# A change to a kernel

A Trainium2 kernel in raw Bass. Each change is traced through the code before it is run; then its result is given, and at the end why.

## The inputs

From the reference program:

~~~python
kernel_name = 'mk_decoder_postln_d1_seqx_r8_f940e2'
~~~

The reference program's inputs, by name, type and shape:

~~~text
x: float32 [16, 128, 256]
fside_S2_0: float32 [128]
ctx_2048: float32 [16, 128, 256]
L0_attn_wq: float32 [256, 256]
L0_attn_wk: float32 [256, 256]
L0_attn_wv: float32 [256, 256]
L0_attn_wo: float32 [256, 256]
L0_attn_fq1_w: float32 [16, 16]
L0_attn_fq1_b: float32 [16]
L0_attn_fq2_w: float32 [16, 16]
L0_attn_fq2_b: float32 [16]
L0_attn_fk1_w: float32 [16, 16]
L0_attn_fk1_b: float32 [16]
L0_attn_fk2_w: float32 [16, 16]
L0_attn_fk2_b: float32 [16]
L0_attn_norm_w: float32 [16]
L0_xattn_k: float32 [16, 256]
L0_ffn_gate_W_packed: int32 [2048, 128]
L0_ffn_gate_scales: float32 [2048, 8]
L0_ffn_up_W_packed: int32 [2048, 128]
L0_ffn_up_scales: float32 [2048, 8]
L0_ffn_down_W_packed: int32 [256, 1024]
L0_ffn_down_scales: float32 [256, 64]
~~~

## The kernel

This version passes the check below. Parts that the changes do not touch are left out, as marked.

~~~python
import concourse.bass as bass
from concourse import mybir
from contextlib import ExitStack
F32 = mybir.dt.float32
F32R = mybir.dt.float32r
I32 = mybir.dt.int32
F16 = mybir.dt.float16
ALU = mybir.AluOpType
ACT = mybir.ActivationFunctionType
AX = mybir.AxisListType
P = 128
B, S, D = 16, 128, 256
H, DK = 16, 16
NB = 4
G = B // NB
T = NB * S
KT = D // P
HT = 8
CH, CI = 16, 8
F = 2048
NT = F // P
# ... lines 22 to 24 left out
NU_S = KT * NB
# ... lines 26 to 28 left out
def count(eng, sem, per_group, g, k):
    value = per_group * g + k
    if isinstance(value, int) and value <= 0:
        return
    eng.wait_ge(sem, value)
def nothing(*_):
    pass
def decoder_layer(nc, x, xT, ctx, ctxT, wq, wk, wvT, woT, fT, bias, skip, toep,
# ... lines 37 to 40 left out
    xT_v = xT.rearrange("(k p) t -> p k t", p=P)
    ctxT_v = ctxT.rearrange("(k p) t -> p k t", p=P)
    with ExitStack() as stack:
        def sb(name, shape, dt=F32):
            return stack.enter_context(nc.sbuf_tensor(name, shape, dt))
        def sem(name):
            return stack.enter_context(nc.semaphore(name))
        fold_hi = sb("fold_hi", [P, 4, KT, D], F32R)
        fold_lo = sb("fold_lo", [P, 4, KT, D], F32R)
# ... lines 50 to 64 left out
        with ExitStack() as early:
            def sbe(name, shape, dt=F32):
                return early.enter_context(nc.sbuf_tensor(name, shape, dt))
            wv_sb = sbe("wv_sb", [P, KT, D])
            xT_sb = sbe("xT_sb", [P, KT, T])
# ... lines 70 to 73 left out
        xT_hi = sb("xT_hi", [P, KT, T], F32R)
        x_sb = sb("x_sb", [P, NB, D])
        ctxT_sb = sb("ctxT_sb", [P, KT, T])
        res_sb = ctxT_sb[:].rearrange("p k (b t) -> p (k b t)", b=NB).rearrange("p (b f) -> p b f", f=D)
        gate_q = sb("gate_q", [P, 2, T])
# ... lines 79 to 81 left out
        qT_sb = sb("qT_sb", [P, KT, T])
        rms_sb = x1T_sb = qT_sb
        kT_sb = sb("kT_sb", [P, KT, T])
# ... lines 85 to 93 left out
        x2_sb = sb("x2_sb", [P, NB, D])
        qbd = sb("qbd", [P, 4, T])
# ... lines 96 to 98 left out
        front_ps = stack.enter_context(nc.psum_tensor("front_bank", [P, 4, T], F32))
        psum = [None] * 4 + [stack.enter_context(nc.psum_tensor(f"bank{i}", [P, T], F32)) for i in range(4, 8)]
        fb = [front_ps[:, i, :] for i in range(4)]
        def o_part(mt):
            return front_ps[:, :, 256 + mt * S:256 + (mt + 1) * S]
        def factor_part(mt):
            return front_ps[:, :, mt * S:(mt + 1) * S]
        def by_seq(tile, mt):
# ... lines 107 to 112 stand in the diff
        ld_fold, ld_wo, ld_factors, ld_small, ld_xT, ld_x, ld_ctxT, ld_ctx, stored = sems(
            "ld_fold", "ld_wo", "ld_factors", "ld_small", "ld_xT", "ld_x", "ld_ctxT", "ld_ctx", "stored")
        ld_w = sems("ld_w_even", "ld_w_odd")
        ld_toep = sems(*[f"ld_toep{i}" for i in range(NTOEP)])
        fold_mm, proj_mm, v_mm, s_mm, o_mm, ms_mm, rT_mm, wo_mm, x1T_mm = sems(
            "fold_mm", "proj_mm", "v_mm", "s_mm", "o_mm", "ms_mm", "rT_mm", "wo_mm", "x1T_mm")
        y_mm, cT_mm, skip_mm, x2T_mm, gate_mm, up_mm, down_mm = sems(
            "y_mm", "cT_mm", "skip_mm", "x2T_mm", "gate_mm", "up_mm", "down_mm")
        foldhi_ready, foldlo_ready, wvhi_ready, wvlo_ready, xhi_ready, xlo_ready = sems(
            "foldhi_ready", "foldlo_ready", "wvhi_ready", "wvlo_ready", "xhi_ready", "xlo_ready")
        q2_ready, v_ready, sq_ready, wide_ready, rT_ready, x1T_ready = sems(
            "q2_ready", "v_ready", "sq_ready", "wide_ready", "rT_ready", "x1T_ready")
        x2hi_ready, gelu_ready, ihi_ready, whi_ready = sems(
            "x2hi_ready", "gelu_ready", "ihi_ready", "whi_ready")
        dve_const, bd_ready, qk_ready, sm_ready, on_ready, z_ready, conv_ready = sems(
            "dve_const", "bd_ready", "qk_ready", "sm_ready", "on_ready", "z_ready", "conv_ready")
        ms_ready, newton_step, rms_ready, half_ready, sk_ready, x2lo_ready, inter_ready, ilo_ready = sems(
            "ms_ready", "newton_step", "rms_ready", "half_ready", "sk_ready", "x2lo_ready", "inter_ready", "ilo_ready")
        shifted, masked, deq_ready, wlo_ready = sems("shifted", "masked", "deq_ready", "wlo_ready")
        y_ready, st_ready, mv_ready, ve_ready, ln_ready = (
            sems(*[f"{n}{i}" for i in (1, 2, 3)]) for n in ("y_ready", "st_ready", "mv_ready", "ve_ready", "ln_ready"))
# ... lines 134 to 144 left out
        x2T_hi = sb("x2T_hi", [P, 2, T], F32R)
# ... lines 146 to 170 left out
        slots[9] = [("norm", 0), pause, ("x1T", 0)]
# ... lines 172 to 174 left out
        last_slots = [[] for _ in range(NT)]
# ... lines 176 to 181 left out
        last_slots[13], last_slots[14], last_slots[15] = join[0:3], join[3:6], [("norm2", 0)]
        def stages(g, s, third):
            now = (last_slots if g == G - 1 else slots)[s]
            cut = ((0, 0, 0, 0), (0, 1, 1, 1), (0, 1, 2, 2), (0, 1, 2, 3), (0, 1, 2, 4), (0, 1, 3, 5))[len(now)]
# ... lines 186 to 192 stand in the diff
        def is_last(g):
            return g == G - 1
# ... lines 195 to 201 stand in the diff
                for _ in range(times):
                    for n in pieces:
                        unpack(n)
                        break
            def run(g, stages):
                for name, k in stages:
                    if name in front:
                        front[name](g, k)
            def slot(prev, g, s, times=(0, 0, 0)):
                for i, part in enumerate((gate, up, down)):
                    beside(times[i])
                    part(prev, s)
                    if g is not None:
                        run(g, stages(g, s, i))
            beside(START)
            turn(None, None, 0, lambda pair: beside(1))
            for s in range(NT):
                for stage in slots[s]:
# ... lines 220 to 226 stand in the diff
                turn(g - 2, g - 1, g)
                for s in range(NT):
                    slot(g - 1, g, s)
            turn(G - 2, G - 1, None)
            for s in range(NT):
                slot(G - 1, None, s)
            finish()
        def spread_waits(eng, g, u):
            mt, b = u // NB, u % NB
            count(eng, qk_ready, 4, g, 2 * mt + 1)
            if u >= 4:
                count(eng, s_mm, NU_S, g, u - 3)
            elif u < 2:
                count(eng, y_mm, 16, g, 0)
                count(eng, conv_ready, 16, g, 0)
            return mt, b
        block = stack.enter_context(nc.Block())
        @block.sync
# ... lines 245 to 254 stand in the diff
                else:
                    count(sp, stored, 16, g, -16)
                sp.dma_start(ctxT_sb[:], ctxT_v[:, :, bass.ds(tok, T)]).then_inc(ld_ctxT, 16)
                count(sp, x2_ready, NB, g, 0)
                sp.dma_start(x_sb[:], x_v[:, bass.ds(seq, NB), :]).then_inc(ld_x, 16)
                sp.dma_start(ctx_sb[:], ctx_v[:, bass.ds(seq, NB), :]).then_inc(ld_ctx, 16)
            sp.dma_start(raw_wq, wq.rearrange("(k p) n -> p k n", p=P)).then_inc(ld_fold, 16)
            sp.dma_start(raw_wk, wk.rearrange("(k p) n -> p k n", p=P)).then_inc(ld_fold, 16)
            load_xT(0, 0)
            def fetch(u):
                m, c = units[u]
                codes, scales = packed[m]
                sp.dma_start(raw_w[:, u % 2, :], codes[:, c * QC:(c + 1) * QC]).then_inc(ld_w[u % 2], 16)
                src = scales[:, c * QC:(c + 1) * QC].unsqueeze(1).broadcast_to([HT, P // HT, QC])
                sp.dma_start(raw_s[:, u % 2, :], src).then_inc(ld_w[u % 2], 16)
            fetch(0)
# ... lines 271 to 276 stand in the diff
                fetch(u)
            with sp.Fori(2, G) as g:
                load(g)
            for j in range(2):
                sp.wait_ge(res_ready, NB * (G - 1) + 2 * j + 2)
                pair = slice(2 * j, 2 * j + 2)
                at = (G - 1) * NB + 2 * j
                sp.dma_start(out_v[:, at:at + 2, :], res_sb[:, pair]).then_inc(last_stored, 16)
            sp.wait_ge(stored, 16 * (G - 1))
            sp.wait_ge(last_stored, 32)
        @block.gpsimd
        def _(pool):
# ... lines 289 to 295 left out
            masks = ((head_one, HT, DK), (skip_mat, CH, CI))
# ... lines 297 to 313 left out
            def spread(g, u):
                mt, b = spread_waits(pool, g, u)
                nc.gpsimd.tensor_tensor(q_two[:, u % 4, 0:2],
                                        qT_sb[:, mt, b * S:(b + 1) * S].unsqueeze(1).broadcast_to([P, 2, S]),
                                        half_sel[:].unsqueeze(2).broadcast_to([P, 2, S]),
                                        ALU.mult).then_inc(spread_ready[1], 1)
            def score(g, u):
                if u + 2 < NU_S and u % 2:
                    spread(g, u + 2)
            def norm(g, _):
# ... lines 324 to 338 left out
            def products(g, h):
# ... lines 340 to 344 left out
                for kt in range(KT):
# ... lines 346 to 349 left out
                    nc.gpsimd.tensor_tensor(pairs(kv_sb, h % 2)[:, kt], v_i, c_j, ALU.mult).then_inc(kv_ready, 1)
            def turn(done, prev, g, beside=nothing):
                if prev is not None and not is_last(prev):
                    rstd(prev, 1)
                if g is not None:
                    for pair in range(4):
                        beside(pair)
                    spread(g, 1)
                if done is not None:
                    rstd(done, 2)
                    at = done * NB if isinstance(done, int) else pool.snap(done * NB)
                    count(pool, res_ready, NB, done, NB)
                    pool.dma_start(out_v[:, bass.ds(at, NB), :], res_sb).then_inc(stored, 16)
# ... lines 363 to 367 left out
        def _(act):
            def split_x(g):
                for kt in range(KT):
                    count(act, ld_xT, 16, g, 16)
                    nc.scalar.activation(xT_hi[:, kt, :], xT_sb[:, kt, :], ACT.Copy)\
                        .then_inc(xhi_ready, 1)
# ... lines 374 to 378 left out
            for i in range(4):
                if i == 2:
                    split_x(0)
                act.wait_ge(fold_mm, i + 1)
# ... lines 383 to 385 left out
            nc.scalar.activation(wv_hi[:], wv_sb[:], ACT.Copy).then_inc(wvhi_ready, 1)
            act.wait_ge(filled, 6)
            act.wait_ge(bd_ready, 1)
            def unpack(step):
                n = step - 1
                if 0 <= n < NU:
                    m, c = units[n]
                    act.wait_ge(deq_ready, n + 1)
                    nc.scalar.activation(ffn_hi[:, m, :, c * QC:(c + 1) * QC], weight[:, n % 2], ACT.Copy)\
                        .then_inc(whi_ready, 1)
            def proj(g, p):
                is_q = p % 4 == 0
                count(act, proj_mm, 8, g, p + 1)
# ... lines 399 to 405 stand in the diff
                count(act, v_mm, 2, g, j + 1)
# ... lines 407 to 413 stand in the diff
                    last = nc.scalar.activation(q_two[:, u % 4, k], qT_sb[:, mt, b * S:(b + 1) * S],
                                                ACT.Copy, scale=half_sel[:, k:k + 1])
                last.then_inc(spread_ready[0], 1)
            def score(g, u):
# ... lines 418 to 423 stand in the diff
                nc.scalar.activation(by_seq(rms_sb, mt), o_part(mt), ACT.Square).then_inc(sq_ready, 1)
            def wide(g, _):
                count(act, ms_mm, 2, g, 2)
                count(act, rms_ready, 1, g, 1)
                nc.scalar.activation(rms_sb[:].rearrange("p k (n e) -> p (k n) e", e=DK),
                                     inv_rms[:].unsqueeze(2).broadcast_to([P, NB * H, DK]), ACT.Copy)\
                    .then_inc(wide_ready, 1)
            def factor(g, _):
                count(act, rT_mm, 2, g, 2)
                for mt in range(KT):
                    nc.scalar.activation(by_seq(fac_sb, mt), factor_part(mt), ACT.Copy).then_inc(rT_ready, 1)
            def x1T(g, _):
                for j in range(KT):
                    count(act, x1T_mm, 2, g, j + 1)
                    nc.scalar.activation(x1T_sb[:, j, :], fb[2 + j][:, :], ACT.Copy).then_inc(x1T_ready, 1)
# ... lines 439 to 443 left out
                act.dma_start(toep_sb[:, h % NTOEP, :], toep[h]).then_inc(ld_toep[h % NTOEP], 16)
            def conv(g, h):
                if h + NTOEP - 1 < CH:
                    load_filter(g, h + NTOEP - 1)
# ... lines 448 to 456 stand in the diff
                        beside(p // 2)
# ... lines 458 to 466 stand in the diff
                count(act, gate_mm, NT, g, n + 1)
                if n >= 2:
                    count(act, down_mm, NT, g, n - 1)
                nc.scalar.activation(inter[:, n % 2, :], gate_ps[:, :], ACT.Gelu_apprx_tanh).then_inc(gelu_ready, 1)
            def inner_hi(g, n):
                count(act, inter_ready, NT, g, n + 1)
                if n >= 2:
                    count(act, down_mm, NT, g, n - 1)
                nc.scalar.activation(inter_hi[:, n % 2, :], inter[:, n % 2, :], ACT.Copy).then_inc(ihi_ready, 1)
            schedule(act, turn, {"score": score, "squares": squares, "wide": wide, "factor": factor, "x1T": x1T,
                                 "norm": norm, "conv": conv},
                     gelu, inner_hi, nothing, unpack, nothing)
        @block.vector
        def _(dve):
            def split_x(g):
                for kt in range(KT):
                    count(dve, xhi_ready, 2, g, kt + 1)
                    nc.vector.tensor_tensor(xT_lo[:, kt, :], xT_sb[:, kt, :],
                                            xT_hi[:, kt, :].bitcast(F32), ALU.subtract).then_inc(xlo_ready, 1)
# ... lines 486 to 496 left out
            nc.vector.tensor_scalar(b_small[:, 5:6], b_small[:, 1:2], DK ** -0.5, None, ALU.mult).then_inc(bd_ready, 1)
            dve.wait_ge(ld_wo, 32)
            nc.vector.tensor_scalar(wo_sb[:], wo_sb[:], b_small[:, 4:5], None, ALU.mult).then_inc(dve_const, 1)
            for i in range(4):
# ... lines 501 to 503 left out
                nc.vector.tensor_tensor(fold_lo[:, i].rearrange("p k n -> p (k n)"), fb[i][:, :],
                                        fold_hi[:, i].rearrange("p k n -> p (k n)").bitcast(F32), ALU.subtract)\
                    .then_inc(foldlo_ready, 1)
# ... lines 507 to 534 left out
            def proj(g, p):
                mt, is_q = p // 4, p % 4 == 1
                count(dve, proj_mm, 8, g, p + 1)
                count(dve, q2_ready, 4, g, p // 2 + 1)
                if is_q:
# ... lines 540 to 546 stand in the diff
                if u == NU_S:
                    return
                count(dve, s_mm, NU_S, g, u + 1)
                count(dve, o_mm, NU_S, g, u)
                nc.vector.tensor_tensor(sc_sb.rearrange("p (r k) c -> p r k c", k=2),
# ... lines 552 to 557 stand in the diff
                    count(dve, wide_ready, 1, g, 0)
                nc.vector.tensor_scalar(mean_sq[:], fb[0][:, 0:NB * H], 1.0 / DK, RMS_EPS, ALU.mult, ALU.add)\
                    .then_inc(ms_ready, 1)
                count(dve, ms_ready, 1, g, 1)
# ... lines 562 to 575 left out
            def factor(g, _):
# ... lines 577 to 597 left out
            def normalise(g, ln, tile, into):
                for b in range(NB):
                    if b % 2 == 0:
                        count(dve, rstd_ready[ln], 2, g, b // 2 + 1)
                    nc.vector.tensor_scalar(into[:, b, :], tile[:, b, :], mv[:, ln, b, 0:1], ve[:, ln, b:b + 1],
                                            ALU.subtract, ALU.mult).then_inc(ln_ready[ln], 1)
            def outproj(g, j):
# ... lines 605 to 607 left out
                nc.vector.tensor_tensor(both, fb[j][:, :], both, ALU.add).then_inc(y_ready[0], 1)
                count(dve, y_ready[0], 2, g, j + 1)
                stats(g, 0, x_sb, j)
            def norm(g, _):
# ... lines 612 to 615 left out
            def conv_sum(g, h):
                count(dve, y_mm, 16, g, h + 1)
                count(dve, ld_ctxT, 16, g, 16)
                if h >= 2:
                    count(dve, conv_ready, 16, g, h - 1)
                for lt in range(KT):
                    c_i = channels(ctxT_sb, lt, h).unsqueeze(2).broadcast_to([P, NB, CI, CI])
                    last = nc.vector.tensor_tensor(pairs(z_sb, h % 2)[:, lt],
                                                   fb[h % 2][:, :].rearrange("p (k b j i) -> p k b j i", k=KT, b=NB, i=CI)[:, lt],
                                                   c_i, ALU.mult)
                last.then_inc(z_ready, 1)
                count(dve, z_ready, 16, g, h + 1)
                nc.vector.tensor_reduce(conv_sb[:, :, :, h * CI:(h + 1) * CI], pairs(z_sb, h % 2), AX.X, ALU.add)\
                    .then_inc(conv_ready, 1)
            def pair_of(tile, j):
                return tile[:, 2 * j:2 * j + 2].rearrange("p b f -> p (b f)")
            def gated_skip(g, j):
                count(dve, skip_mm, 2, g, j + 1)
                nc.vector.tensor_tensor(pair_of(ctx_sb, j), skip_bank(g, j)[:, :], pair_of(ctx_sb, j), ALU.mult)\
                    .then_inc(sk_ready, 1)
            def add_conv(g, j):
                count(dve, cT_mm, 2, g, j + 1)
                nc.vector.tensor_tensor(pair_of(x_sb, j), fb[2 + j][:, :], pair_of(x_sb, j), ALU.add)\
                    .then_inc(half_ready, 1)
            def add_skip(g, j):
                count(dve, half_ready, 2, g, j + 1)
                count(dve, sk_ready, 2, g, j + 1)
                nc.vector.tensor_tensor(pair_of(x_sb, j), pair_of(x_sb, j), pair_of(ctx_sb, j), ALU.add)\
                    .then_inc(y_ready[1], 1)
# ... lines 645 to 647 left out
            def x2_rest(g, j):
                add_skip(g, j)
                count(dve, y_ready[1], 2, g, j + 1)
                stats(g, 1, x_sb, j)
            def join(g, k):
# ... lines 653 to 660 left out
                elif k == 3:
                    x2_rest(g, 0)
                elif k == 4:
                    add_skip(g, 1)
                else:
                    count(dve, y_ready[1], 2, g, 2)
                    stats(g, 1, x_sb, 1)
            def norm2(g, _):
                normalise(g, 1, x_sb, x2_of(g))
            def total(done):
                count(dve, down_mm, NT, done, NT)
                for j in range(2):
                    nc.vector.tensor_tensor(res_sb[:, 2 * j:2 * j + 2].rearrange("p b f -> p (b f)"), down_ps[j][:, :],
                                            x2_of(done)[:, 2 * j:2 * j + 2].rearrange("p b f -> p (b f)"), ALU.add)\
                        .then_inc(y_ready[2], 1)
            def turn(done, prev, g, beside=nothing):
# ... lines 677 to 682 stand in the diff
                    if not isinstance(g, int) or g:
                        split_x(g)
                if done is not None:
                    total(done)
                if prev is not None:
                    x2_half(prev, 0)
                    x2_rest(prev, 0)
                if g is not None:
                    proj(g, 1)
                    beside(0)
                if prev is not None:
                    x2_half(prev, 1)
                if g is not None:
                    proj(g, 3)
                    beside(1)
                if prev is not None:
                    x2_rest(prev, 1)
                if g is not None:
                    proj(g, 5)
                    beside(2)
                if prev is not None:
                    if done is not None:
                        count(dve, y_ready[2], 2, done, 2)
                    normalise(prev, 1, x_sb, x2_sb)
                if g is not None:
                    proj(g, 7)
                    beside(3)
                if done is not None:
                    count(dve, y_ready[2], 2, done, 2)
                    stats(done, 2, res_sb, 0)
                    stats(done, 2, res_sb, 1)
                if prev is not None:
                    split_x2(prev)
                if done is not None:
                    normalise(done, 2, res_sb, res_sb)
            def split_x2(g):
                for w in range(2):
# ... lines 720 to 725 stand in the diff
                count(dve, y_ready[2], 2, done, 2)
                stats(done, 2, res_sb, 0)
                stats(done, 2, res_sb, 1)
                normalise(done, 2, res_sb, res_sb)
            def split(g, n):
                count(dve, ihi_ready, NT, g, n + 1)
                if n >= 2:
                    count(dve, down_mm, NT, g, n - 1)
                nc.vector.tensor_tensor(inter_lo[:, n % 2, :], inter[:, n % 2, :], inter_hi[:, n % 2, :].bitcast(F32),
                                        ALU.subtract).then_inc(ilo_ready, 1)
            def inner(g, n):
                count(dve, up_mm, NT, g, n + 1)
                count(dve, gelu_ready, NT, g, n + 1)
                nc.vector.tensor_tensor(inter[:, n % 2, :], up_ps[:, :], inter[:, n % 2, :], ALU.mult).then_inc(inter_ready, 1)
            def finish():
                g = G - 1
                dve.wait_ge(stored, 16 * g)
                for j in range(2):
                    pair = slice(2 * j, 2 * j + 2)
                    dve.wait_ge(last_mm, j + 1)
                    nc.vector.tensor_tensor(res_sb[:, pair].rearrange("p b f -> p (b f)"), down_ps[j][:, :],
                                            x2_of(g)[:, pair].rearrange("p b f -> p (b f)"), ALU.add)\
                        .then_inc(y_ready[2], 1)
                    dve.wait_ge(y_ready[2], 2 * g + j + 1)
                    for b in (2 * j, 2 * j + 1):
                        nc.vector.bn_stats(st[:, 2, b, :], res_sb[:, b, :]).then_inc(st_ready[2], 1)
                for j in range(2):
                    pair = slice(2 * j, 2 * j + 2)
# ... lines 754 to 756 left out
                    dve.wait_ge(mv_ready[2], NB * g + 2 * j + 2)
                    nc.vector.tensor_scalar(ve[:, 2, pair], mv[:, 2, pair, 1], LN_EPS, None, ALU.add)\
                        .then_inc(ve_ready[2], 1)
                for b in range(NB):
# ... lines 761 to 767 stand in the diff
            pe.wait_ge(ld_fold, 32)
            for i in range(4):
                pe.wait_ge(dve_const, i + 1)
                raw = raw_wq if i < 2 else raw_wk
                for kt in range(KT):
                    for mt in range(KT):
                        at = kt * D + mt * P
                        last = nc.tensor.matmul(fb[i][:, at:at + P], raw[:, mt, kt * P:(kt + 1) * P], f_bd[:, i, :],
                                                start=True, stop=True)
                last.then_inc(fold_mm, 1)
            pe.wait_ge(ld_wo, 32)
            pe.wait_ge(dve_const, 8)
# ... lines 780 to 786 stand in the diff
                nc.tensor.matmul(ps, w_lo, x_hi, start=False, stop=False, skip_group_check=True)
# ... lines 788 to 818 stand in the diff
            def score(g, u):
                if u:
                    v = u - 1
                    mt, b = v // NB, v % NB
                    if v == 0:
                        count(pe, v_ready, 2, g, 2)
                    count(pe, sm_ready, NU_S, g, v + 1)
                    for odd in range(2):
                        for pair in range(4):
                            last = nc.tensor.matmul(
                                front_ps[32 * pair:32 * pair + 32, b, 256 + mt * S:256 + (mt + 1) * S],
                                v_sb[:, b, 4 * mt + pair, DK * odd:DK * odd + 2 * DK],
                                sc_sb[:, 2 * pair + odd, :], start=odd == 0, stop=odd == 1)
                    last.then_inc(o_mm, 1)
                if u < NU_S:
                    mt, b = u // NB, u % NB
                    if u == 0:
                        count(pe, qk_ready, 4, g, 4)
                        count(pe, v_ready, 2, g, 2)
                    count(pe, spread_ready[u % 2], NU_S // 2, g, u // 2 + 1)
                    for r in range(4):
                        rows = slice(32 * r, 32 * r + 32)
                        last = nc.tensor.matmul(front_ps[:, r, 0:2 * P].rearrange("p (k c) -> p k c", c=P),
                                                kT_sb[rows, mt, b * S:(b + 1) * S], q_two[rows, u % 4, 0:2],
                                                start=True, stop=True)
                    last.then_inc(s_mm, 1)
                keep_busy(g, 8 if u < NU_S else 4)
            def sums(g, mt):
                count(pe, sq_ready, 2, g, 2)
                for b in range(NB):
                    at = b * H + mt * HT
# ... lines 850 to 857 stand in the diff
                for mt in range(KT):
                    for b in range(NB):
# ... lines 860 to 866 stand in the diff
                    for kt in range(KT):
                        last = nc.tensor.matmul(fb[j][:, (b % 2) * D:(b % 2 + 1) * D],
# ... lines 869 to 876 stand in the diff
                    for j in range(KT):
                        last = nc.tensor.transpose(fb[2 + j][:, b * S:(b + 1) * S], x_sb[:, b, j * P:(j + 1) * P],
                                                   ident[:])
                        if b == NB - 1:
# ... lines 881 to 886 stand in the diff
                    count(pe, z_ready, 16, g, h - 1)
                n = NB * CI * CI
                diag, off = toep_sb[:, h % NTOEP, 0:P], toep_sb[:, h % NTOEP, P:2 * P]
                kv = kv_sb[:, h % 2, :]
                nc.tensor.matmul(fb[h % 2][:, 0:n], diag, kv[:, 0:n], start=True, stop=True)
                nc.tensor.matmul(fb[h % 2][:, n:2 * n], off, kv[:, 0:n], start=True, stop=False)
                count(pe, kv_ready, 32, g, 2 * h + 2)
                nc.tensor.matmul(fb[h % 2][:, n:2 * n], diag, kv[:, n:2 * n], start=False, stop=True).then_inc(y_mm, 1)
# ... lines 895 to 901 stand in the diff
            def conv_back(g):
                count(pe, conv_ready, 16, g, 16)
                for j in range(2):
                    for b in (2 * j, 2 * j + 1):
                        for lt in range(KT):
                            at = (b % 2) * D + lt * P
                            last = nc.tensor.transpose(fb[2 + j][:, at:at + P], conv_sb[:, lt, b, :], ident[:])
                    last.then_inc(cT_mm, 1)
            def join(g, k):
                if k == 0:
                    skips(g)
                elif k == 1:
                    conv_back(g)
            def x2T(g):
# ... lines 916 to 921 stand in the diff
                    count(pe, x2_ready, NB, g, b + 1)
                    for w in range(2):
                        last = nc.tensor.transpose(x2T_ps[w][:, b * S:(b + 1) * S], x2_of(g)[:, b, w::2], ident[:])
                        if b == NB - 1:
                            last.then_inc(x2T_mm, 1)
            def turn(done, prev, g, beside=nothing):
# ... lines 928 to 933 stand in the diff
                if prev is not None:
                    skips(prev)
                    conv_back(prev)
                if g is not None:
                    for p in range(8):
                        proj(g, p)
                    vproj(g, 0)
                if prev is not None:
                    x2T(prev)
                if g is not None:
                    vproj(g, 1)
            def weights_ready(g, n, m):
                if isinstance(g, int) and g == 0 and n % 2 == 0:
                    pe.wait_ge(wlo_ready, 3 * (n // 2) + m)
            def down(g, n, pair_done=None):
# ... lines 949 to 951 left out
                cols = slice(n // 2 * D, (n // 2 + 1) * D)
                for b in range(NB):
                    toks = slice(b * S, (b + 1) * S)
                    last = split_mm(down_ps[b // 2][:, (b % 2) * D:(b % 2 + 1) * D],
# ... lines 956 to 958 left out
                    if pair_done is not None and b % 2:
                        last.then_inc(pair_done, 1)
                if pair_done is None:
                    last.then_inc(down_mm, 1)
            def times_x2(g, n, m, ps, free, done):
# ... lines 964 to 966 left out
                cols = slice(n * P, (n + 1) * P)
                for w in range(2):
# ... lines 969 to 971 left out
                    last = split_mm(ps[:, :], ffn_hi[:, m, w, cols], ffn_lo[:, m, w, cols],
                                    x2T_hi[:, w, :], x2T_lo[:, w, :], w == 0, w == 1)
                last.then_inc(done, 1)
# ... lines 975 to 1028 left out
~~~

## The check

Each version is built for the chip and then run in the instruction-level simulator with its race detector on. The run must end, and the outputs must be finite and agree with the reference within bounds. A version can fail by a data race, a semaphore race, a deadlock, NaN or inf, wrong values, a read of memory that it has not written, or a refusal by the build. The simulator fills memory that was never written with NaN and refuses most reads of bytes that still belong to an earlier tile.

## Change 1, to the kernel above

~~~diff
--- before.py
+++ after.py
@@ -107,6 +107,7 @@
             return tile[:, mt, :].rearrange("p (b t) -> p b t", t=S)
         gate_ps, up_ps = psum[4], psum[5]
         down_ps = psum[6:8]
+        ffn_banks = psum[4:8]
         skip_ps = x2T_ps = psum[4:6]
         def sems(*names):
             return [sem(n) for n in names]
@@ -186,7 +187,7 @@
             return now[cut[third]:cut[third + 1]]
         def with_piece(name, k):
             return name in ("rms", "wide", "factor", "norm") or name == "score" and k < NU_S
-        SECOND = [(0, 1, 0) if 3 <= s <= 9 else (0, 0, 0) for s in range(NT)]
+        SECOND = [(0, 1, 0) if 1 <= s <= 9 else (0, 0, 0) for s in range(NT)]
         START = 1
         FIRST = START + 4 + sum(with_piece(*stage) for slot in slots for stage in slot)
         UNITS_FIRST = FIRST + 2
@@ -195,7 +196,15 @@
         def x2_of(g):
             return x_sb if is_last(g) else x2_sb
         def skip_bank(g, j):
-            return fb[j] if is_last(g) else skip_ps[j]
+            return fb[j] if is_last(g) or g == 0 else skip_ps[j]
+        def ahead(g):
+            return g == 1
+        def proj_bank(g, p):
+            if not ahead(g):
+                return fb[p % 2]
+            return ffn_banks[p] if p < 4 else fb[p - 4]
+        def v_bank(g, j):
+            return fb[j] if ahead(g) else fb[2 + j]
         def schedule(eng, turn, front, gate, up, down, unpack, finish):
             pieces = iter(range(NU + 2))
             def beside(times=1):
@@ -220,7 +229,7 @@
                     run(0, [stage])
                     if with_piece(*stage):
                         beside()
-            turn(None, 0, 1, lambda pair: beside(pair // 2))
+            turn(None, 0, 1)
             for s in range(NT):
                 slot(0, 1, s, SECOND[s])
             for g in range(2, G):
@@ -245,10 +254,12 @@
         def _(sp):
             def load_xT(g, tok):
                 count(sp, v_mm, 2, g, 0)
+                if not isinstance(g, int):
+                    count(sp, proj_mm, 8, g, 0)
                 sp.dma_start(xT_sb[:], xT_v[:, :, bass.ds(tok, T)]).then_inc(ld_xT, 16)
             def load(g):
                 tok, seq = (g * T, g * NB) if isinstance(g, int) else (sp.snap(g * T), sp.snap(g * NB))
-                if not isinstance(g, int) or g:
+                if not isinstance(g, int):
                     load_xT(g, tok)
                 if isinstance(g, int):
                     sp.wait_ge(*((z_ready, 16 * g) if g else (fold_mm, 4)))
@@ -271,6 +282,8 @@
             fetch(1)
             load(0)
             for u in range(2, len(units)):
+                if u == START + 4 + NU_S // 2:
+                    load_xT(1, T)
                 if u == UNITS_FIRST:
                     load(1)
                 sp.wait_ge(deq_ready, u - 1)
@@ -399,7 +412,7 @@
                 count(act, qk_ready, 4, g, p // 2 - 1)
                 if p < 4:
                     count(act, cT_mm, 2, g, 0)
-                nc.scalar.activation(gate_q[:, (p // 2) % 2, :], fb[0][:, :], ACT.Identity,
+                nc.scalar.activation(gate_q[:, (p // 2) % 2, :], proj_bank(g, p)[:, :], ACT.Identity,
                                      scale=DK ** -0.5 if is_q else 1.0,
                                      bias=b_small[:, 5:6] if is_q else b_small[:, 3:4]).then_inc(q2_ready, 1)
             def vproj(g, j):
@@ -407,7 +420,7 @@
                 count(act, o_mm, NU_S, g, 0)
                 nc.scalar.activation(
                     v_sb[:, 2 * j:2 * j + 2].rearrange("p b t (w e) -> p (b t) w e", e=DK)[:, :, 0:3:2, :],
-                    fb[2 + j][:, :].rearrange("p (n w e) -> p n w e", w=2, e=DK), ACT.Copy).then_inc(v_ready, 1)
+                    v_bank(g, j)[:, :].rearrange("p (n w e) -> p n w e", w=2, e=DK), ACT.Copy).then_inc(v_ready, 1)
             def spread(g, u):
                 mt, b = spread_waits(act, g, u)
                 for k in range(2):
@@ -418,6 +431,10 @@
                 if u + 2 < NU_S and u % 2 == 0:
                     spread(g, u + 2)
             def squares(g, mt):
+                spread_done_and_square(g, mt)
+                if mt == KT - 1 and ahead(g + 1):
+                    split_x(g + 1)
+            def spread_done_and_square(g, mt):
                 count(act, o_mm, NU_S, g, NU_S)
                 count(act, spread_ready[0], NU_S // 2, g, 2 * mt + 2)
                 count(act, spread_ready[1], NU_S // 2, g, 2 * mt + 2)
@@ -448,9 +465,24 @@
             def norm(g, _):
                 for h in range(NTOEP - 1):
                     load_filter(g, h)
+                if ahead(g + 1):
+                    vproj(g + 1, 0)
+                    vproj(g + 1, 1)
+            def round_x2(g):
+                for w in range(2):
+                    count(act, x2T_mm, 2, g, w + 1)
+                    nc.scalar.activation(x2T_hi[:, w, :], x2T_ps[w][:, :], ACT.Copy).then_inc(x2hi_ready, 1)
             def turn(done, prev, g, beside=nothing):
+                if g is not None and ahead(g):
+                    proj(g, 0)
+                    proj(g, 2)
+                    round_x2(prev)
+                    proj(g, 4)
+                    proj(g, 6)
+                    spread(g, 0)
+                    return
                 if g is not None:
-                    if not isinstance(g, int) or g:
+                    if g:
                         split_x(g)
                     for p in range(0, 8, 2):
                         proj(g, p)
@@ -458,9 +490,7 @@
                     spread(g, 0)
                     vproj(g, 0)
                 if prev is not None:
-                    for w in range(2):
-                        count(act, x2T_mm, 2, prev, w + 1)
-                        nc.scalar.activation(x2T_hi[:, w, :], x2T_ps[w][:, :], ACT.Copy).then_inc(x2hi_ready, 1)
+                    round_x2(prev)
                 if g is not None:
                     vproj(g, 1)
             def gelu(g, n):
@@ -540,7 +570,7 @@
                     count(dve, on_ready, 2, g, 0)
                 else:
                     count(dve, skip_mm, 2, g, 0)
-                nc.vector.scalar_tensor_tensor((qT_sb if is_q else kT_sb)[:, mt, :], fb[1][:, :],
+                nc.vector.scalar_tensor_tensor((qT_sb if is_q else kT_sb)[:, mt, :], proj_bank(g, p)[:, :],
                                                b_small[:, 0:1] if is_q else b_small[:, 2:3],
                                                gate_q[:, (p // 2) % 2, :], ALU.add, ALU.mult).then_inc(qk_ready, 1)
             def score(g, u):
@@ -552,6 +582,9 @@
                                         front_ps[:, :, 0:2 * P].rearrange("p r (k c) -> p r k c", c=P),
                                         causal[:].unsqueeze(1).unsqueeze(1).broadcast_to([P, 4, 2, P]), ALU.mult)\
                     .then_inc(sm_ready, 1)
+            def squares(g, mt):
+                if mt == KT - 1 and ahead(g + 1):
+                    split_x(g + 1)
             def rms(g, _):
                 count(dve, ms_mm, 2, g, 2)
                 if not isinstance(g, int) or g:
@@ -677,6 +710,9 @@
                 if prev is not None and is_last(prev):
                     last_turn(done, prev)
                     return
+                if g is not None and ahead(g):
+                    second_turn(prev, g)
+                    return
                 if prev is not None:
                     conv_sum(prev, CH - 1)
                 if g is not None:
@@ -720,6 +756,20 @@
                     count(dve, x2hi_ready, 2, g, w + 1)
                     nc.vector.tensor_tensor(x2T_lo[:, w, :], x2T_ps[w][:, :], x2T_hi[:, w, :].bitcast(F32),
                                             ALU.subtract).then_inc(x2lo_ready, 1)
+            def second_turn(prev, g):
+                conv_sum(prev, CH - 1)
+                gated_skip(prev, 0)
+                gated_skip(prev, 1)
+                add_conv(prev, 0)
+                x2_rest(prev, 0)
+                add_conv(prev, 1)
+                x2_rest(prev, 1)
+                proj(g, 1)
+                normalise(prev, 1, x_sb, x2_sb)
+                proj(g, 3)
+                split_x2(prev)
+                proj(g, 5)
+                proj(g, 7)
             def last_turn(done, prev):
                 split_x2(prev)
                 total(done)
@@ -761,7 +811,7 @@
                     dve.wait_ge(rstd_ready[2], 2 * g + b // 2 + 1)
                     nc.vector.tensor_scalar(res_sb[:, b, :], res_sb[:, b, :], mv[:, 2, b, 0:1], ve[:, 2, b:b + 1],
                                             ALU.subtract, ALU.mult).then_inc(res_ready, 1)
-            schedule(dve, turn, {"score": score, "rms": rms, "factor": factor, "outproj": outproj, "norm": norm,
+            schedule(dve, turn, {"score": score, "squares": squares, "rms": rms, "factor": factor, "outproj": outproj, "norm": norm,
                                  "conv": conv, "join": join, "norm2": norm2}, nothing, inner, split, unpack, finish)
         @block.tensor
         def _(pe):
@@ -780,7 +830,8 @@
             def keep_busy(g, times):
                 if isinstance(g, int) and g == 0:
                     for _ in range(times):
-                        nc.tensor.matmul(down_ps[1][:, :], fold_hi[:, 0, 0, 0:P], xT_hi[:, 0, :],
+                        nc.tensor.matmul(down_ps[1][:, :], fold_hi[:, 0, 0, 0:P],
+                                         fold_hi[:, 0].rearrange("p k n -> p (k n)"),
                                          start=True, stop=True, skip_group_check=True)
             def split_mm(ps, w_hi, w_lo, x_hi, x_lo, start, stop):
                 nc.tensor.matmul(ps, w_hi, x_lo, start=start, stop=False, skip_group_check=True)
@@ -788,31 +839,40 @@
                 return nc.tensor.matmul(ps, w_hi, x_hi, start=False, stop=stop, skip_group_check=True)
             def proj(g, p):
                 mt, is_k, first = p // 4, p % 4 // 2, p % 2
-                if p == 0:
-                    count(pe, z_ready, 16, g, 0)
-                if isinstance(g, int) and g == 0:
-                    pe.wait_ge(foldlo_ready, 2 if p < 2 else 4)
-                if first:
-                    count(pe, qk_ready, 4, g, p // 2)
+                if ahead(g):
+                    if p in (4, 5):
+                        pe.wait_ge(sk_ready, 2 * (g - 1) + p - 3)
+                    elif p > 5:
+                        pe.wait_ge(half_ready, 2 * (g - 1) + p - 5)
                 else:
-                    count(pe, q2_ready, 4, g, p // 2)
+                    if p == 0:
+                        count(pe, sk_ready, 2, g, 0)
+                        count(pe, z_ready, 16, g, 0)
+                    if g == 0:
+                        pe.wait_ge(foldlo_ready, 2 if p < 2 else 4)
+                    if first:
+                        count(pe, qk_ready, 4, g, p // 2)
+                    else:
+                        count(pe, q2_ready, 4, g, p // 2)
                 i = 2 * is_k + (0 if first else 1)
                 cols = slice(mt * P, (mt + 1) * P)
                 for kt in range(KT):
                     if p == 0:
                         count(pe, xlo_ready, 2, g, kt + 1)
-                    last = split_mm(fb[first][:, :], fold_hi[:, i, kt, cols], fold_lo[:, i, kt, cols],
+                    last = split_mm(proj_bank(g, p)[:, :], fold_hi[:, i, kt, cols], fold_lo[:, i, kt, cols],
                                     xT_hi[:, kt, :], xT_lo[:, kt, :], kt == 0, kt == KT - 1)
                 last.then_inc(proj_mm, 1)
             def vproj(g, j):
-                if j == 0:
+                if ahead(g):
+                    pe.wait_ge(y_ready[0], 2 * (g - 1) + j + 1)
+                elif j == 0:
                     count(pe, half_ready, 2, g, 0)
                     if isinstance(g, int) and g == 0:
                         pe.wait_ge(wvlo_ready, 1)
                 for b in (2 * j, 2 * j + 1):
                     for kt in range(KT):
                         toks = slice(b * S, (b + 1) * S)
-                        last = split_mm(fb[2 + j][:, (b % 2) * D:(b % 2 + 1) * D], xT_hi[:, kt, toks],
+                        last = split_mm(v_bank(g, j)[:, (b % 2) * D:(b % 2 + 1) * D], xT_hi[:, kt, toks],
                                         xT_lo[:, kt, toks], wv_hi[:, kt, :], wv_lo[:, kt, :],
                                         kt == 0, kt == KT - 1)
                 last.then_inc(v_mm, 1)
@@ -850,8 +910,9 @@
                     last = nc.tensor.matmul(fb[0][:, at:at + HT], rms_sb[:, mt, b * S:(b + 1) * S], head_sel[:],
                                             start=True, stop=True)
                 last.then_inc(ms_mm, 1)
-                if mt == KT - 1:
-                    keep_busy(g, 15)
+                if mt == KT - 1 and ahead(g + 1):
+                    for p in range(3):
+                        proj(g + 1, p)
             def factor(g, _):
                 count(pe, wide_ready, 1, g, 1)
                 wide = rms_sb[:].rearrange("p k t -> p (k t)")
@@ -860,7 +921,9 @@
                         at = b * D + mt * P
                         last = nc.tensor.transpose(front_ps[:, b, mt * S:(mt + 1) * S], wide[:, at:at + P], ident[:])
                     last.then_inc(rT_mm, 1)
-                keep_busy(g, 8)
+                if ahead(g + 1):
+                    proj(g + 1, 3)
+                keep_busy(g, 3)
             def outproj(g, j):
                 count(pe, on_ready, 2, g, 2)
                 for b in (2 * j, 2 * j + 1):
@@ -869,8 +932,9 @@
                                                 o_sb[:, kt, b * S:(b + 1) * S], wo_sb[:, kt, :],
                                                 start=kt == 0, stop=kt == KT - 1)
                 last.then_inc(wo_mm, 1)
-                if j:
-                    keep_busy(g, 10)
+                if j and ahead(g + 1):
+                    vproj(g + 1, 0)
+                    vproj(g + 1, 1)
             def x1T(g, _):
                 for b in range(NB):
                     count(pe, x1_ready, NB, g, b + 1)
@@ -881,6 +945,8 @@
                             last.then_inc(x1T_mm, 1)
                 keep_busy(g, 4)
             def conv(g, h):
+                if ahead(g + 1) and h < 2:
+                    pe.wait_ge(v_ready, 2 * g + h + 3)
                 count(pe, ld_toep[h % NTOEP], 16 * CH // NTOEP, g, 16 * (h // NTOEP + 1))
                 count(pe, kv_ready, 32, g, 2 * h + 1)
                 if h >= 2:
@@ -895,7 +961,7 @@
             def skips(g):
                 for j in range(2):
                     count(pe, prod_ready, 2, g, j + 1)
-                    if is_last(g):
+                    if is_last(g) or ahead(g + 1):
                         pe.wait_ge(z_ready, 16 * g + CH - 1 + j)
                     nc.tensor.matmul(skip_bank(g, j)[:, :], skip_mat[:].rearrange("p h i -> p (h i)"), prod_sb[:, j, :],
                                      start=True, stop=True).then_inc(skip_mm, 1)
@@ -916,6 +982,9 @@
                 if is_last(g):
                     pe.wait_ge(gelu_ready, NT * g)
                     pe.wait_ge(inter_ready, NT * g)
+                elif g == 0:
+                    pe.wait_ge(q2_ready, 5)
+                    pe.wait_ge(qk_ready, 5)
                 else:
                     count(pe, sk_ready, 2, g, 2)
                 for b in range(NB):
@@ -928,6 +997,13 @@
                 if prev is not None and is_last(prev):
                     x2T(prev)
                     down(done, NT - 1)
+                    return
+                if g is not None and ahead(g):
+                    skips(prev)
+                    conv_back(prev)
+                    for p in range(4, 8):
+                        proj(g, p)
+                    x2T(prev)
                     return
                 if done is not None:
                     down(done, NT - 1)
~~~

### Trace

1. Hunks in order.
   - `ffn_banks = psum[4:8]` names four banks.
   - `SECOND` gives pieces at slots 1–9, and `turn(None, 0, 1)` loses its besides.
   - `skip_bank` sends group 0 to `fb[j]`. `ahead`, `proj_bank` and `v_bank` move group 1's projections to banks 4–7, then `fb[0..3]`, and v to `fb[0..1]`.
   - SP: `load_xT(1, T)` moves into the fetch loop, with a `proj_mm` wait for non-integer g.
   - ACT: `proj`, `vproj`, `squares`, `norm`, `round_x2` and `turn` follow the new banks.
   - DVE: `proj`, new `squares`, `second_turn`, schedule entry.
   - PE: `keep_busy` takes a new moving operand. `proj` and `vproj` get new waits. `sums`, `factor` and `outproj` issue group 1 work. `conv`, `skips`, `x2T` and `turn` change.

2. Piece count. With 8 scores plus `rms`, `wide`, `factor` and `norm`, `FIRST` = 1 + 4 + 12 = 17 if each stage occurs once in the partly hidden slot list. Before: 17 + 2 from the turn + 7 = 26. After: 17 + 0 + 9 = 26. The total is preserved. SP fetches units up to `UNITS_FIRST - 1` before `load(1)` blocks on `z_ready`, which matches the 17 pieces run before the turn. No starvation.

3. The early load. `START + 4 + NU_S // 2` = 9. At u = 9, `load_xT(1, T)` waits `v_mm` ≥ 2, meaning group 0's vproj matmuls are done. Those consumed both splits of `xT_sb`, so nothing still reads it. `v_mm` does not depend on fetches past unit 9. For g ≥ 2, group 1's vproj now runs before its proj 4–7; the added `proj_mm` ≥ 8g wait covers the SP loop. Closed.

4. Can `split_x(1)` overwrite `xT_hi` while group 0 reads it? ACT runs it after `count(act, o_mm, NU_S, g, NU_S)`, i.e. `o_mm` ≥ 8, later on PE than proj and vproj of group 0. The other reader on PE was `keep_busy`, which now streams `fold_hi[:, 0]`. The new operand is 2 × 256 = 512 columns of F32R, matching a 512-column bank, and is written before PE passes `foldlo_ready` in proj. DVE's `xT_lo` waits `xhi_ready` ≥ 3, 4, so the same order holds. Closed.

5. v banks. PE `vproj(1, j)` after `outproj(0, 1)` waits `y_ready[0]` ≥ 1, then 2, which DVE raises after reading `fb[j]`. ACT reads `fb[j]` in `norm` and raises `v_ready` to 3 and 4. PE `conv(0, 0)` and `conv(0, 1)` wait `2*g + h + 3` = 3 and 4 before overwriting. `v_sb` is rewritten after `o_mm` ≥ 8. Closed.

6. The turn. `skips(0)` writes `fb[0]` and `fb[1]` after `z_ready` ≥ 15 and 16; conv h = 14 used `fb[0]` and h = 15 used `fb[1]`, and DVE's z product read each. Proj p = 4, 5 wait `sk_ready` ≥ 1, 2; p = 6, 7 wait `half_ready` ≥ 1, 2. DVE's `second_turn` raises all four without needing group 1. `x2T(0)` into banks 4 and 5 waits `q2_ready` ≥ 5 and `qk_ready` ≥ 5: the reads of proj 0 and proj 1. ACT does proj 0, proj 2, `round_x2`; the latter needs `x2_ready` from DVE `normalise`, which follows DVE proj 1, which needs only `q2_ready` 5. DVE proj 3 precedes `split_x2`. No cycle appears.

7. Life of the four pulled-ahead results. In `sums(0, 1)` PE issues p = 0, 1, 2 into `psum[4]`, `psum[5]`, `psum[6]`. In `factor(0)` it issues p = 3 into `ffn_banks[3]` = `psum[7]`. Does anything write those banks before the readers? `keep_busy` writes `down_ps[1][:, :]`, and `down_ps = psum[6:8]`, so `down_ps[1]` is `psum[7]`. The two names denote one bank.

8. Where `keep_busy` remains. It runs in `score` (before `sums`, so harmless), in `factor` and in `x1T`. `sums` and `outproj` lost theirs. In `factor`:
   `if ahead(g + 1):` / `proj(g + 1, 3)` / `keep_busy(g, 3)`.
   With g = 0, `ahead(1)` is true and `isinstance(g, int) and g == 0` is true. So three matmuls with `start=True, stop=True` over all 512 columns follow proj 3 into the same bank. `x1T(0)` adds four more. The Trainium skill's PSUM page says a first matmul of a group clears the bits over the bank and overwrites, so the projection is replaced, not added to.

9. Could proj 3 be consumed earlier? Its reader is DVE `proj(1, 3)`: `nc.vector.scalar_tensor_tensor(... kT_sb)[:, mt, :], proj_bank(g, p)[:, :]`, with mt = 0 and `is_q` false. It occurs in `second_turn`, after `conv_sum(0, 15)`, which waits `y_mm` ≥ 16. PE issues that matmul after `factor` and `x1T`, and the Trainium skill's TensorE page says matmuls start and complete in program order. So the read always comes after the seven fillers: an ordered read, not a race, and of written finite bytes.

10. Effect. `kT_sb[:, 0, :]` for group 1 becomes (fold_hi product + bias) × `gate_q`, with the product formed from query fold weights and unrelated to x. The mt = 0 half of the heads, 8 of 16, get keys with one gated factor wrong for four of the sixteen sequences. Scores in units 0–3 of group 1 are wrong, and these flow through the attention output, the normalisation and `outproj`. The gap is finite, not a rounding difference. The rms norm that follows can hide a uniform scale but not a changed mix of values.

11. Remaining banks. `psum[6]` (p = 2) is not touched by `keep_busy`. Group 0's `down` reuses banks 6 and 7 only after the gate and up work; the printed DVE order puts proj 3 ahead of `split_x2`, though the `down` and `times_x2` wait lines are left out. No earlier stop was found.

12. Weighing. The waits around the moved banks close where printed, and no cycle or unordered pair appeared. The overwrite of `psum[7]` is certain on every schedule, because both writers share PE's order and the reader comes after both. The run is expected to end with finite but wrong outputs for sequences 4–7.

Verdict before the run: it gives wrong values (chance of passing: 4 in 100).

### Result

The version deadlocked.

~~~text
DeadlockException: Deadlock detected!
simulate(): machine quiescent with 7 timeline(s) still parked — deadlock:
  Core 0: PE waits for DVE, DVE waits for PE.
  The program has branches, so an instruction said to be still to come may never run.
  Core 0: PE is stuck at I-4410 (EventSemaphore, just before kernel.py:837): sk_ready (Sem158) is 3 and must be >= 4. DVE I-2184 (TensorTensor, kernel.py:667) would add 1, but comes 2 instructions after I-2181, where DVE is stuck; 4 more instructions would add to it.
  Core 0: DVE is stuck at I-2181 (EventSemaphore, just before kernel.py:573): proj_mm (Sem116) is 16 and must be >= 18. PE I-4418 (Matmult, kernel.py:839) would add 1, but comes 7 instructions after I-4410, where PE is stuck; 15 more instructions would add to it.
  Core 0: ACT is stuck at I-863 (EventSemaphore, just before kernel.py:415): proj_mm (Sem116) is 16 and must be >= 17. PE I-4418 (Matmult, kernel.py:839) would add 1, but comes 7 instructions after I-4410, where PE is stuck; 15 more instructions would add to it.
  Core 0: SP is stuck at I-157 (DMACopy, kernel.py:268): stored (Sem108) is 0 and must be >= 16. PL I-357 (DMACopy, kernel.py:375) would add 16, but comes 6 instructions after I-345, where PL is stuck; 2 more instructions would add to it.
  Core 0: PL is stuck at I-345 (TensorTensor, kernel.py:325): ve_ready2 (Sem176) is 2 and must be >= 3. DVE I-2202 (TensorScalarPtr, kernel.py:626) would add 1, but comes 14 instructions after I-2181, where DVE is stuck; 5 more instructions would add to it.
~~~

## Trying a fix

PE waits in `proj(2, 0)` for `sk_ready` ≥ 2·2 = 4 and has 3. Groups 0 and 1 raise it twice each. In DVE's ordinary `turn`, group 1's second increment lies in `x2_half(prev, 1)`, after `proj(g, 1)`. That call needs `proj_mm` ≥ 8·2 + 2 = 18; it is 16, because PE has not issued `proj(2, 0)`. The change's `count(pe, sk_ready, 2, g, 0)` closes this circle. The wait protects nothing here: only group 0 and the last group put skips in `fb`. Group 1 takes the `ahead` branch with its own waits, and groups 2 and 3 follow skips in `skip_ps`. A repair drops it and keeps `z_ready`. Steps 7 and 8 found a separate fault, fillers over `psum[7]`; `proj(1, 3)` must follow the last filler, in `x1T`.

~~~diff
--- before.py
+++ after.py
@@ -847,5 +847,4 @@
                 else:
                     if p == 0:
-                        count(pe, sk_ready, 2, g, 0)
                         count(pe, z_ready, 16, g, 0)
                     if g == 0:
@@ -922,6 +921,4 @@
                         last = nc.tensor.transpose(front_ps[:, b, mt * S:(mt + 1) * S], wide[:, at:at + P], ident[:])
                     last.then_inc(rT_mm, 1)
-                if ahead(g + 1):
-                    proj(g + 1, 3)
                 keep_busy(g, 3)
             def outproj(g, j):
@@ -945,4 +942,6 @@
                             last.then_inc(x1T_mm, 1)
                 keep_busy(g, 4)
+                if ahead(g + 1):
+                    proj(g + 1, 3)
             def conv(g, h):
                 if ahead(g + 1) and h < 2:
~~~

`proj(2, 0)` then waits only for group 1's z products, as before the change, so DVE can pass `proj(2, 1)` and reach its second gated skip. `proj(1, 3)` keeps its place after p = 2 in the `proj_mm` count, and no printed filler follows it before DVE reads `psum[7]` in `second_turn`. The remaining risk is a race or a wait in left-out lines, such as those of `down`, that the deadlock hid. The printed order covers them, so passing is likely. Chance of passing: 84 in 100.

The patched version passed the check.

The run confirms that the patched version ends with right values; it was not run on a chip. The patch cures the cycle. It also places `proj(1, 3)` later in PE's order, after `x1T`. That move was not tested alone. "waits only for group 1's z products" is false: `proj(2, 0)` also waits `q2_ready` ≥ 8 and `xlo_ready`. Placing the second skip increment in `x2_half(prev, 1)` guessed at left-out lines. "The printed order covers them" was unsupported: printed lines cannot settle the waits of left-out ones, such as those of `down`; only the run speaks for these.

## Why change 1 failed

A wait may name only an increment that the engine raising it can reach without a result that the waiter gives only after that wait. Before the change, PE's `proj` took its first bank without a wait for `sk_ready`, and DVE's turn could interleave projections with the skip work. The rule comes from the code and message. A chip would hang too: the Trainium skill's page on debugging hangs lists an unsatisfiable set of semaphore waits as a cause.

The trace in hindsight. Step 6 traced only the turn with g = 1, and step 12 then stated falsely that "no cycle or unordered pair appeared". The added `count(pe, sk_ready, 2, g, 0)` in the `else` branch was never quoted or run for g = 2. Evaluating it there and walking the printed DVE `turn` would have shown `proj(g, 1)` standing before `x2_half(prev, 1)`. The body of `x2_half` is left out, but the general path of `turn` names `gated_skip` nowhere in its printed lines, and the message places the missing increment after DVE's wait.

The overwrite of `psum[7]` in steps 7 and 8 holds on the printed lines. Its effect on the outputs was not run, because the deadlock came first. The patched version does not have it: `proj(g + 1, 3)` now follows the fillers in both `factor` and `x1T`. Step 12's expectation that the run would end with wrong outputs was false: the run deadlocked, and an output fault shows only in a run that ends. Step 6 was also inexact in saying that DVE's `proj(1, 1)` "needs only `q2_ready` 5": it also waits `proj_mm` ≥ 10, which PE raises in `sums(0, 1)`, so no cycle arises there.

To carry over. When a change adds a per-group wait that the first groups skip, evaluate it for the first group that takes it, and check that the awaited increment does not stand, directly or through another engine, behind a wait for a result that the waiter gives only after its own wait.
